# A change to a kernel

A Trainium2 kernel in raw Bass. Each change is traced through the code before it is run; then its result is given, and at the end why.

## The inputs

From the reference program:

~~~python
kernel_name = 'mk_conv_preact_d4_conv_nhwc768_r4_266d65'
~~~

The reference program's inputs, by name, type and shape:

~~~text
x: float32 [8, 32, 32, 192]
L0_conv_rope: float32 [1024, 32]
L0_conv_qkv_w: float32 [192, 576]
L0_conv_qkv_b: float32 [576]
L0_conv_proj_w: float32 [192, 192]
L0_conv_proj_b: float32 [192]
L1_conv_in_proj_w: float32 [192, 192]
L1_conv_conv_w: float32 [96, 1, 3, 3]
L1_conv_conv_b: float32 [96]
L1_conv_x_proj_w: float32 [4, 44, 96]
L1_conv_dt_projs_w: float32 [4, 96, 12]
L1_conv_dt_projs_b: float32 [4, 96]
L1_conv_A_logs: float32 [384, 16]
L1_conv_Ds: float32 [384]
L1_conv_out_norm_g: float32 [96]
L1_conv_out_norm_b: float32 [96]
L1_conv_out_proj_w: float32 [192, 96]
L2_conv_qkv_w: float32 [576, 192]
L2_conv_qkv_b: float32 [576]
L2_conv_proj_w: float32 [192, 192]
L2_conv_proj_b: float32 [192]
L2_conv_rel_pos_h: float32 [27, 16]
L2_conv_rel_pos_w: float32 [27, 16]
L3_conv_w_qkv: float32 [192, 576]
L3_conv_w_out: float32 [192, 192]
~~~

## The kernel

This version passes the check below. Parts that the changes do not touch are left out, as marked.

~~~python
from contextlib import ExitStack
import numpy as np
import concourse.bass as bass
from concourse import mybir
F32 = mybir.dt.float32
F32R = mybir.dt.float32r
BF16 = mybir.dt.bfloat16
ALU = mybir.AluOpType
ACT = mybir.ActivationFunctionType
AX = mybir.AxisListType
B, H, W, C = 8, 32, 32, 192
N = H * W
NH, HD = 12, 16
CP = 96
NC = C // CP
P = 128
NT = N // P
# ... lines 18 to 20 left out
HC = NH // NC
QR = 3 * HD
TWO = (2, 1)
THREE = (3, 2, 1)
BR = sum(THREE) * HD
DR = QR + 2 * W
VC = 32
VW = HD + 1
# ... lines 29 to 32 left out
KD, NS, R = 4, 16, 12
DB = P // NS
NG = CP // DB
# ... lines 36 to 40 left out
PARTS = {"A": 3, "C": 3, "D": 2}
JOB_OUT = {L: 16 * n for L, n in PARTS.items()}
HEAD_IN = {"A": 16 * 2 * len(THREE), "C": 16 * 2 * len(THREE), "D": 16 * 2 * len(TWO)}
MAX_IN = {"A": 16 * MB, "C": 16 * MB, "D": 16 * MR}
OUT_IN = 16 * 2 * NHF
BACK_IN = 16 * HC
# ... lines 47 to 49 left out
def constants():
# ... lines 51 to 56 left out
    for j in range(CP):
        d = j % HD
        if d < HD // 2:
            rot[j + HD // 2, j] = -1.0
        else:
            rot[j - HD // 2, j] = 1.0
# ... lines 63 to 73 left out
    spread = np.zeros((CP, NG, P), np.float32)
    for g in range(NG):
        spread[DB * g + p // NS, g, p] = 1.0
    c["spread"] = spread
# ... lines 78 to 82 left out
    lo[THREE[0] * HD:, 0] = -1.0
    lo[(THREE[0] + THREE[1]) * HD:, 1] = -1.0
    c["lorows"] = lo
    return c
LAYERS = ("A", "B", "C", "D")
ATTN = ("A", "C", "D")
BIASED = ("A", "C")
# ... lines 90 to 93 left out
        self.x_in = sem("x_in")
        self.x_done = sem("x_done")
        self.x_out = sem("x_out")
        self.stats = sem("stats")
        self.stat_sums = sem("stat_sums")
        self.sums_used = sem("sums_used")
        self.var = sem("var")
        self.rstd = sem("rstd")
        self.xn = sem("xn")
class HeadSignals:
    def __init__(self, sem):
        self.qk_ps = sem("qk_ps")
        self.top = sem("top")
        self.low = sem("low")
# ... lines 108 to 113 stand in the diff
        self.o_in = [sem(f"o_in{i}") for i in range(2)]
        self.rdn = sem("rdn")
        self.rd_out = sem("rd_out")
        self.rb_in = sem("rb_in")
        self.oc = [sem(f"oc{i}") for i in range(NC)]
        self.proj_ps = sem("proj_ps")
class LayerSignals:
    def __init__(self, sem, L):
        if L == "A":
            self.raw = sem(f"{L}_raw")
            self.rot_ps = sem(f"{L}_rot_ps")
            self.turned = sem(f"{L}_turned")
            self.cosine = sem(f"{L}_cosine")
            self.rotated = sem(f"{L}_rotated")
        if L != "D":
            self.rest = sem(f"{L}_rest")
# ... lines 130 to 141 left out
        self.heads = [sem(f"{L}_heads{i}") for i in range(NBUF)]
# ... lines 143 to 181 left out
def allocate(nc, ctx):
# ... lines 183 to 187 left out
    m.ring = ps("ring", [P, SLOTS, N])
    m.s1 = m.ring[:, 0, :].rearrange("p (a n) -> p a n", a=2)
    m.s2 = m.ring[:, 1:SLOTS, :]
# ... lines 191 to 207 left out
    for L in ATTN:
        m.w[L] = Space()
        m.w[L].qkv = sb(ctx, f"qkv_w{L}", [CP, NC, 3 * C])
        m.w[L].proj = sb(ctx, f"proj_w{L}", [CP, NC, C])
        if L in BIASED:
# ... lines 213 to 228 left out
    m.spread = sb(ctx, "spread", [CP, NG, P], F32R)
# ... lines 230 to 243 left out
    with ExitStack() as attn:
        m.vo = [sb(attn, f"vo{i}", [P, NT, NH * VW + VC - VW]) for i in range(2)]
# ... lines 246 to 250 left out
        m.rb = sb(attn, "rb", [CP, N])
        m.dn = [sb(attn, f"dn{i}", [NT * HC, P]) for i in range(NC)]
        m.rdn = [sb(attn, f"rdn{i}", [NT * HC, P]) for i in range(NC)]
        m.mx = [sb(attn, f"mx{i}", [P, NT]) for i in range(2)]
        m.nm = sb(attn, "nm", [NT, MR, P], F32R)
        m.nb = sb(attn, "nb", [NT, MB, P], BF16)
        m.nr = sb(attn, "nr", [NT, P])
# ... lines 258 to 265 left out
                m.rs = sb(rope, "rs", [CP, N])
# ... lines 267 to 288 left out
    m.qkd = nc.dram_tensor("qk_split", (2, 2, 2, C, N), F32, kind="Internal").ap()
    m.qkp = nc.dram_tensor("qk_parts", (2, 2, 3, C, N), BF16, kind="Internal").ap()
    m.xd = {L: nc.dram_tensor(f"x_{L}", (B, NC, CP, N), F32, kind="Internal").ap() for L in LAYERS[:-1]}
    m.far = nc.dram_tensor("far_rounded", (DR - QR, N), F32, kind="Internal").ap()
    m.near = nc.dram_tensor("near_rounded", (DR - QR + MR, N), F32, kind="Internal").ap()
    m.rd = nc.dram_tensor("reciprocals", (NC, NT * HC, P), F32, kind="Internal").ap()
    def sem(name):
        return ctx.enter_context(nc.semaphore(name))
# ... lines 297 to 309 left out
    m.s["B"] = ScanSignals(sem, "B")
    return m
def turns(L, img):
    return B * LAYERS.index(L) + img
def begin(eng, m, L):
    if L != LAYERS[0]:
        eng.wait_ge(m.i.x_out, 16 * turns(L, 0))
def load_image(sp, m, L, img, src):
    if img >= 1:
        sp.wait_ge(m.i.x_in, 16 * turns(L, img))
    if img >= 2:
        sp.wait_ge(m.i.x_out, 16 * (turns(L, img) - 1))
    sp.dma_start(m.x[img % 2][:], src[img:img + 1].rearrange("a c p n -> p (a c) n")).then_inc(m.i.x_in, 16)
def store_image(sp, m, L, img, dst):
    sp.wait_ge(m.i.x_done, NC * (turns(L, img) + 1))
    sp.dma_start(dst[img:img + 1].rearrange("a c p n -> p (a c) n"), m.x[img % 2][:]).then_inc(m.i.x_out, 16)
# ... lines 326 to 328 left out
def norm_moments(nc, m, turn):
    nc.vector.drain()
    for c in range(NC):
        nc.vector.bn_aggr(m.mv[:, c, :], m.gn[:, c, :, :])
    nc.vector.drain()
    nc.vector.tensor_tensor(m.gt[:], m.mv[:, :, 0], m.mv[:, :, 0], ALU.mult)
    nc.vector.drain()
    nc.vector.tensor_tensor(m.mv[:, :, 1], m.mv[:, :, 1], m.gt[:], ALU.add).then_inc(m.i.stats, 1)
def norm_variance(nc, dve, m, sums, turn):
    dve.wait_ge(m.i.stat_sums, turn + 1)
    nc.vector.tensor_copy(m.gs[:], sums.rearrange("p (c s) -> p c s", c=NC)).then_inc(m.i.sums_used, 1)
    nc.vector.drain()
    nc.vector.tensor_tensor(m.gt[:], m.gs[:, :, 0], m.gs[:, :, 0], ALU.mult)
    nc.vector.drain()
    nc.vector.tensor_tensor(m.gv[:], m.gs[:, :, 1], m.gt[:], ALU.subtract).then_inc(m.i.var, 1)
def norm_apply(nc, dve, m, x, turn):
    dve.wait_ge(m.i.rstd, turn + 1)
    for c in range(NC):
        nc.vector.tensor_scalar(m.xn[:, c, :], x[:, c, :], m.gs[:, c, 0:1], m.gr[:, c:c + 1],
                                ALU.subtract, ALU.mult).then_inc(m.i.xn, 1)
def norm_scalar(nc, act, m, turn):
    act.wait_ge(m.i.var, turn + 1)
    nc.scalar.activation(m.gl[:], m.gv[:], ACT.Ln, bias=m.eps[:, 0:1])
    nc.scalar.drain()
    nc.scalar.activation(m.gr[:], m.gl[:], ACT.Exp, scale=-0.5).then_inc(m.i.rstd, 1)
def norm_tensor(nc, pe, m, out, turn):
    pe.wait_ge(m.i.stats, turn + 1)
# ... lines 356 to 359 left out
SLOTS = 3
STEPS = {"A": NT, "C": NT, "D": NT // 2}
LEAD = {"A": 13, "C": 13, "D": 8}
# ... lines 363 to 365 left out
AHEAD = {"A": dict(norm=42, jobs=(48, 52, 60, 64), tokens=(54, 57)),
         "C": dict(norm=42, jobs=(48, 52, 58, 62), tokens=(54, 56)),
         "D": dict(norm=27, jobs=(32, 35, 38, 41), tokens=(34, 37))}
JOB_LAGS = {"A": dict(job=0, raw=0, rot=2, turn=2, cosine=2, sum=4, top=5, rest=6, mid=7, low=8, part=9),
            "C": dict(job=0, top=0, rest=0, mid=1, low=2, part=3),
            "D": dict(job=0, top=0, low=0, part=1)}
BEHIND = {"A": dict(reciprocal=21, back=21, spread=22, normal=22, proj=31),
          "C": dict(reciprocal=20, back=20, spread=21, normal=21, proj=29),
          "D": dict(reciprocal=13, back=13, spread=13, normal=13, proj=20)}
def per_image(L):
    return NH * STEPS[L]
def agenda(L):
    plan = {}
    def put(n, kind, img, i=0):
        plan.setdefault(n, []).append((kind, img, i))
    size, lead = per_image(L), LEAD[L]
    ahead, behind = AHEAD[L], BEHIND[L]
    for img in range(B):
        start = size * (img - 1)
        for c in range(NC):
            put(start + ahead["norm"] + c, "statistics", img, c)
        put(start + ahead["norm"] + 1, "moments", img)
        put(start + ahead["norm"] + 3, "sums", img)
        put(start + ahead["norm"] + 4, "apply", img)
        for i, n in enumerate(ahead["jobs"]):
            for kind, lag in JOB_LAGS[L].items():
                put(start + n + lag, kind, img, i)
        for i, n in enumerate(ahead["tokens"]):
            put(start + n, "tokens", img, i)
        for c, end in ((0, size * img + lead + 7 * STEPS[L] - behind["reciprocal"]), (1, size * (img + 1))):
# ... lines 396 to 403 stand in the diff
def spans(L):
    if L == "D":
        keys = [(W * min(max(FR * t - WIN // 2, 0), H - KROWS), W * KROWS) for t in range(NT)]
        queries = [(P * min(max(t - 1, 0), NT - 3), 3 * P) for t in range(NT)]
    else:
        keys = queries = [(0, N)] * NT
    return keys, queries
def relatives(L, n):
    h, left = divmod(n + 4, STEPS[L])
    return [(h, left)] if L == "C" and 0 <= h < NH * B and left < 2 else []
def maxima_ready(L, n):
    return n % STEPS[L] == 0 and 0 < n <= per_image(L) * B
def ring(L):
    units, plan = [], agenda(L)
    total, lead = per_image(L) * B, LEAD[L]
    for n in turns_of(L, plan):
        for unit in plan.get(n, []):
            if unit[0] in ("sums", "job", "rot", "tokens", "proj"):
# ... lines 422 to 426 left out
        if maxima_ready(L, n):
            units.append(("maxima", n // STEPS[L] - 1))
# ... lines 429 to 431 left out
def slots(L):
    return {unit: i % SLOTS for i, unit in enumerate(ring(L))}
def by_image(ap, axis):
    return ap.rearrange("p (c r) -> p r c", r=H) if axis else ap.rearrange("p (r c) -> p r c", r=H)
def attn_tensor(nc, pe, m, L):
    s, a, w = m.s[L], m.a, m.w[L]
    keys, queries = spans(L)
    steps, total, lead = STEPS[L], per_image(L) * B, LEAD[L]
    images, heads = B * ATTN.index(L), NH * B * ATTN.index(L)
    units, plan = ring(L), agenda(L)
    place = {unit: i for i, unit in enumerate(units)}
    begin(pe, m, L)
    def claim(unit):
        i = place[unit]
        if i >= SLOTS:
            old = units[i - SLOTS]
            if old[0] == "scores":
                pe.wait_ge(s.mx_used, old[1] + 1)
# ... lines 450 to 456 stand in the diff
                pe.wait_ge(m.i.sums_used, turns(L, old[1]) + 1)
            elif old[0] == "tokens":
                pe.wait_ge(a.v_used, 2 * (images + old[1]) + old[2] + 1)
            elif old[0] == "rot":
                pe.wait_ge(s.turned, 4 * old[1] + old[2] + 1)
            elif old[0] == "proj":
                pe.wait_ge(m.i.x_done, NC * turns(L, old[1]) + old[2] + 1)
            elif L == "A":
                pe.wait_ge(s.raw, 4 * old[1] + old[2] + 1)
            elif L == "C":
                pe.wait_ge(s.rest, 4 * old[1] + old[2] + 1)
            else:
                pe.wait_ge(a.low, 4 * (images + old[1]) + old[2] + 1)
        return m.ring[:, i % SLOTS, :]
    def job(img, i):
        which, c = JOBS[i]
        out = claim(("job", img, i))
        if i == 0:
            pe.wait_ge(m.i.xn, NC * (turns(L, img) + 1))
# ... lines 476 to 498 left out
    def project(img, c):
        out = claim(("proj", img, c))
        for kc in range(NC):
            if c == 0:
                pe.wait_ge(a.oc[kc], images + img + 1)
            src = m.ocm[:, kc, :] if kc else m.ocn[:]
            for f in range(NHF):
                last = nc.tensor.matmul(out[0:CP, f * HF:(f + 1) * HF], w.proj[:, kc, c * CP:(c + 1) * CP],
                                        src[:, f * HF:(f + 1) * HF], start=kc == 0, stop=kc == NC - 1)
        last.then_inc(a.proj_ps, 1)
    def arrived(h):
        pe.wait_ge(s.heads[h % NBUF], HEAD_IN[L] * (h // NBUF + 1))
# ... lines 511 to 520 left out
    def scores(n):
        h, i = divmod(n, steps)
        out = claim(("scores", n))
        u = h % NBUF
        if i == 0:
# ... lines 526 to 529 left out
            if h == 0 and L == "D":
                pe.wait_ge(m.rows_in, ROWS_IN)
        for f in range(2):
            if L == "D":
# ... lines 534 to 537 left out
            else:
                q, half = slice(i * P, (i + 1) * P), slice(f * HF, (f + 1) * HF)
                last = nc.tensor.matmul(out[:, half], m.qb[u][0:BR, q], m.kb[u][0:BR, half],
                                        start=True, stop=L == "A")
# ... lines 542 to 544 left out
    def maxima(h):
        out = claim(("maxima", h))
        pe.wait_ge(s.mx_used, steps * (h + 1))
        nc.tensor.transpose(out[0:NT, 0:P], m.mx[h % 2][:], m.ident[:]).then_inc(a.mt, 1)
    def weights(g):
        h, i = divmod(g, steps)
# ... lines 551 to 554 left out
        for f in range(2):
            if L == "D":
# ... lines 557 to 560 left out
            else:
                k, half = slice(i * P, (i + 1) * P), slice(f * HF, (f + 1) * HF)
                last = nc.tensor.matmul(out[:, half], m.kb[u][:, k], m.qb[u][:, half], start=True, stop=L == "A")
# ... lines 564 to 566 left out
    def seen_by(parity, f):
        return [t for t in range(parity, NT, 2) if queries[t][0] < (f + 1) * HF and sum(queries[t]) > f * HF]
    def values(h, i):
        unit = steps * h + (i if L == "D" else 2 * i + 1)
        img, head = divmod(h, NH)
        pe.wait_ge(s.pt, unit + 1)
        if i == 0:
            if heads + h >= 2:
                pe.wait_ge(a.os, heads + h - 1)
            pe.wait_ge(a.v_used, 2 * (images + img + 1))
        for parity in range(2):
            t = 2 * i + parity
            q0, nq = queries[t]
            pt = m.pt[unit % PTB][:, parity * nq:(parity + 1) * nq] if L == "D" else m.pt[(unit - 1 + parity) % PTB]
# ... lines 581 to 587 left out
        last.then_inc(s.pt_used, 1 if L == "D" else 2)
    for n in turns_of(L, plan):
        for kind, img, i in plan.get(n, []):
            if kind == "sums":
                norm_tensor(nc, pe, m, claim((kind, img, i))[0:CP, 0:2 * NC], turns(L, img))
# ... lines 593 to 598 left out
            if kind == "proj":
# ... lines 600 to 604 left out
        if maxima_ready(L, n):
            maxima(n // steps - 1)
        g = n - lead
        if L != "D" and g % 2 == 1 and 3 <= g <= total + 1:
            values(*divmod(g // 2 - 1, steps // 2))
        if 0 <= g < total:
            weights(g)
        if L == "D" and 1 <= g <= total:
            values(*divmod(g - 1, steps))
def attn_scalar(nc, act, m, L):
    s, a, w = m.s[L], m.a, m.w[L]
    steps, total, lead = STEPS[L], per_image(L) * B, LEAD[L]
    images, heads = B * ATTN.index(L), NH * B * ATTN.index(L)
    slot, plan = slots(L), agenda(L)
    _, queries = spans(L)
    begin(act, m, L)
    def biased(out, img, i):
        which, c = JOBS[i]
        nc_bias = w.qkb[:, 2 * which + c:2 * which + c + 1]
        return nc.scalar.activation(out, m.ring[0:CP, slot[("job", img, i)], :], ACT.Identity, bias=nc_bias, scale=1.0)
    def raw(img, i):
        act.wait_ge(a.qk_ps, 4 * (images + img) + i + 1)
        if 4 * img + i >= 2:
            act.wait_ge(a.low, 4 * (images + img) + i - 1)
        biased(m.raw[i % 2][:], img, i).then_inc(s.raw, 1)
    def top(img, i):
# ... lines 631 to 633 left out
        if L == "A":
            act.wait_ge(s.rotated, 4 * img + i + 1)
            nc.scalar.activation(m.part[i % 2][:, 0, :], m.raw[i % 2][:], ACT.Copy).then_inc(a.top, 1)
        if L == "C":
            act.wait_ge(a.qk_ps, 4 * (images + img) + i + 1)
            biased(m.part[i % 2][:, 0, :], img, i).then_inc(a.top, 1)
        if L == "D":
            act.wait_ge(a.qk_ps, 4 * (images + img) + i + 1)
            nc.scalar.activation(m.hi[i % 2][:], m.ring[0:CP, slot[("job", img, i)], :], ACT.Copy).then_inc(a.top, 1)
    def mid(img, i):
        act.wait_ge(s.rest, 4 * img + i + 1)
        nc.scalar.activation(m.part[i % 2][:, 1, :], m.raw[i % 2][:], ACT.Copy).then_inc(s.mid, 1)
    def tokens(img, i):
        act.wait_ge(a.v_ps, 2 * (images + img) + i + 1)
        if img >= 2:
            act.wait_ge(s.pt_used, per_image(L) * (img - 1))
        for f in range(2):
            t = VTILES * i + 2 * f
            dst = m.vo[img % 2][:, t:t + 2, 0:NH * VW].rearrange("p a (h d) -> p a h d", h=NH)[:, :, :, 0:HD]
            psum = m.ring[:, slot[("tokens", img, i)], f * HF:f * HF + 2 * C]
            last = nc.scalar.activation(dst, psum.rearrange("p (a h d) -> p a h d", a=2, h=NH), ACT.Copy)
        last.then_inc(a.v_used, 1)
    def relative(h, axis):
        act.wait_ge(s.rq_ps, 2 * h + axis + 1)
        nc.scalar.activation(m.rq[h % NBUF][axis * H:(axis + 1) * H, :].rearrange("p (r c) -> p r c", r=H),
                             by_image(m.ring[0:H, slot[("relative", h, axis)], :], axis), ACT.Copy).then_inc(s.rq_hi, 1)
    def weights(g):
# ... lines 661 to 663 left out
        ps, pt = m.ring[:, slot[("weights", g)], :], m.pt[g % PTB][:]
        if L == "D":
# ... lines 666 to 668 left out
        nc.scalar.activation(pt, ps, ACT.Exp, scale=1.0 if L == "C" else HD ** -0.5).then_inc(s.pt, 1)
    def outputs(h):
        act.wait_ge(s.pt_used, steps * (h + 1))
        if heads + h >= 2:
            act.wait_ge(a.os, heads + h - 1)
        nc.scalar.activation(m.odd[h % 2][:], m.px[64:P, h % 2, :], ACT.Copy).then_inc(a.odd, 1)
    for n in turns_of(L, plan):
        for kind, img, i in plan.get(n, []):
            if kind == "sums":
                norm_scalar(nc, act, m, turns(L, img))
# ... lines 679 to 691 left out
        if g % steps == 1 and steps < g <= total + 1:
            outputs(g // steps - 1)
def attn_vector(nc, dve, m, L):
    s, a, w = m.s[L], m.a, m.w[L]
    steps, total, lead = STEPS[L], per_image(L) * B, LEAD[L]
    images, heads = B * ATTN.index(L), NH * B * ATTN.index(L)
    slot, plan = slots(L), agenda(L)
    keys, _ = spans(L)
    begin(dve, m, L)
    dve.wait_ge(m.rows_out, 32)
    for i in range(2):
        nc.vector.memset(m.vo[i][:], 1.0)
    if L != "D":
        for u in range(NBUF):
            nc.vector.memset(m.kb[u][BR:BR + MB, :], 1.0)
    if L == "A":
        dve.wait_ge(m.rope_in, 32)
    def turn(img, i):
        dve.wait_ge(s.rot_ps, 4 * img + i + 1)
        nc.vector.tensor_tensor(m.rs[:], m.ring[0:CP, slot[("rot", img, i)], :], m.sin[:], ALU.mult) \
            .then_inc(s.turned, 1)
    def total_of(img, i):
        dve.wait_ge(s.turned, 4 * img + i + 1)
        dve.wait_ge(s.cosine, 4 * img + i + 1)
        nc.vector.tensor_tensor(m.raw[i % 2][:], m.raw[i % 2][:], m.rs[:], ALU.add).then_inc(s.rotated, 1)
    def rest(img, i):
        which, c = JOBS[i]
        dve.wait_ge(a.top, 4 * (images + img) + i + 1)
        raw, hi = m.raw[i % 2][:], m.part[i % 2][:, 0, :]
        if L == "A":
            nc.vector.tensor_tensor(raw, raw, hi, ALU.subtract).then_inc(s.rest, 1)
        else:
            nc.vector.scalar_tensor_tensor(raw, m.ring[0:CP, slot[("job", img, i)], :],
                                           w.qkb[:, 2 * which + c:2 * which + c + 1], hi,
                                           ALU.add, ALU.subtract).then_inc(s.rest, 1)
    def low(img, i):
        if L == "D":
            dve.wait_ge(a.top, 4 * (images + img) + i + 1)
            nc.vector.tensor_tensor(m.lo[i % 2][:], m.ring[0:CP, slot[("job", img, i)], :],
                                    m.hi[i % 2][:].bitcast(F32), ALU.subtract).then_inc(a.low, 1)
        else:
            dve.wait_ge(s.mid, 4 * img + i + 1)
            nc.vector.tensor_tensor(m.part[i % 2][:, 2, :], m.raw[i % 2][:], m.part[i % 2][:, 1, :],
                                    ALU.subtract).then_inc(a.low, 1)
    def relative(h, axis):
# ... lines 737 to 740 left out
        nc.vector.tensor_tensor(lo, by_image(m.ring[0:H, slot[("relative", h, axis)], :], axis), hi,
                                ALU.subtract).then_inc(s.rq, 1)
    def scores(n):
        h, i = divmod(n, steps)
        dve.wait_ge(s.s_ps, n + 1)
        if i == 0 and heads + h >= 2:
            dve.wait_ge(a.mt, heads + h - 1)
        ps = m.ring[:, slot[("scores", n)], :]
        if L == "D":
            out = m.mx[h % 2][:, 2 * i:2 * i + 2]
            ps = ps.rearrange("p (a n) -> p a n", a=2)[:, :, 0:keys[0][1]]
        else:
            out = m.mx[h % 2][:, i:i + 1]
        nc.vector.tensor_reduce(out, ps, AX.X, ALU.max).then_inc(s.mx_used, 1)
    def negated(h):
        dve.wait_ge(a.mt, heads + h + 1)
# ... lines 757 to 771 stand in the diff
            nc.vector.tensor_tensor(m.nb[:, 2, :], m.nr[:], m.nb[:, 1, :], ALU.subtract).then_inc(a.nm, 1)
    def outputs(h):
        dve.wait_ge(a.odd, heads + h + 1)
        if heads + h >= 2:
            dve.wait_ge(a.o_in[h % 2], OUT_IN * ((heads + h) // 2))
        nc.vector.tensor_tensor(m.os[h % 2][:], m.px[0:64, h % 2, :], m.odd[h % 2][:], ALU.add).then_inc(a.os, 1)
    def reciprocal(img, c):
        for p in range(2):
            dve.wait_ge(a.o_in[p], OUT_IN * (heads + NH * img + HC * (c + 1)) // 2)
        if images + img:
            dve.wait_ge(a.rd_out, 16 * (NC * (images + img - 1) + c + 1))
        nc.vector.reciprocal(m.rdn[c][:], m.dn[c][:]).then_inc(a.rdn, 1)
    def residual(img, c):
        x = m.x[img % 2][:, c, :]
        dve.wait_ge(a.proj_ps, NC * (images + img) + c + 1)
        psum = m.ring[0:CP, slot[("proj", img, c)], :]
        if L in BIASED:
            nc.vector.scalar_tensor_tensor(x, psum, w.pb[:, c:c + 1], x, ALU.add, ALU.add).then_inc(m.i.x_done, 1)
# ... lines 790 to 795 stand in the diff
            if kind == "statistics":
                if i == 0:
                    dve.wait_ge(m.i.x_in, 16 * (turns(L, img) + 1))
# ... lines 799 to 822 stand in the diff
            negated(n // steps - 1)
# ... lines 824 to 830 stand in the diff
    if L == "A":
        pool.wait_ge(m.rope_in, 32)
    def cosine(img, i):
        raw = m.raw[i % 2][:]
# ... lines 835 to 840 stand in the diff
        dst = m.ocm[:, c, :] if c else m.ocn[:]
        nc.gpsimd.tensor_tensor(dst, m.ocm[:, c, :], m.rb[:], ALU.mult).then_inc(a.oc[c], 1)
    for n in turns_of(L, plan):
        for kind, img, i in plan.get(n, []):
            if kind == "cosine":
# ... lines 846 to 852 stand in the diff
    plan = agenda(L)
    begin(sp, m, L)
    load_image(sp, m, L, 0, x_from)
    if B > 1:
        load_image(sp, m, L, 1, x_from)
    if L == "A":
        sp.dma_start(m.cos[:], d["cos"]).then_inc(m.rope_in, 16)
        sp.dma_start(m.sin[:], d["sin"]).then_inc(m.rope_in, 16)
    if L == "D":
        for u in range(NBUF):
            sp.dma_start(m.qs[u][QR:DR, :].bitcast(F32), m.far).then_inc(m.rows_in, 16)
            sp.dma_start(m.ks[u][QR:DR + MR, :].bitcast(F32), m.near).then_inc(m.rows_in, 16)
    def part(img, i):
        which, c = JOBS[i]
        rows = slice(c * CP, (c + 1) * CP)
        sp.wait_ge(a.low, 4 * (images + img) + i + 1)
        for p in range(PARTS[L]):
            if L == "D":
                src = (m.hi, m.lo)[p][i % 2][:].bitcast(F32)
                sp.dma_start(m.qkd[img % 2, which, p, rows, :], src).then_inc(s.stored[i % 2], 16)
            else:
                sp.dma_start(m.qkp[img % 2, which, p, rows, :], m.part[i % 2][:, p, :]).then_inc(s.stored[i % 2], 16)
    def load(h, jobs):
        u, row = h % NBUF, h % NH * HD
        for i in range(2):
            sp.wait_ge(s.stored[i], JOB_OUT[L] * (jobs // 2))
        if L == "D":
            sides, src, counts = (m.qs, m.ks), m.qkd, TWO
        else:
            sides, src, counts = (m.qb, m.kb), m.qkp, THREE
        for side in range(2):
            r = 0
            for p, n in enumerate(counts):
                to = sides[side][u][r * HD:(r + n) * HD, :]
                if side == 0:
                    parts = src[h // NH % 2, side, 0:n, row:row + HD, :]
                else:
                    parts = src[h // NH % 2, side, p:p + 1, row:row + HD, :].broadcast_to([n, HD, N])
                if L == "D":
                    to = to.bitcast(F32)
                sp.dma_start(to, parts).then_inc(s.heads[u], 16)
                r += n
    def maxima(h):
        sp.wait_ge(a.nm, heads + h + 1)
        u = h % NBUF
        for r in range(MR if L == "D" else MB):
            if L == "D":
                dst, src = m.qs[u][DR + r:DR + r + 1, :].bitcast(F32), m.nm[:, r, :].bitcast(F32)
            else:
                dst, src = m.qb[u][BR + r:BR + r + 1, :], m.nb[:, r, :]
            sp.dma_start(dst.rearrange("r (t n) -> r t n", t=NT), src).then_inc(s.nm_in, 16)
    def store(h):
        img, head = divmod(h, NH)
        c, i = divmod(head, HC)
        sp.wait_ge(a.os, heads + h + 1)
        if i == 0 and images + img:
            if c == 0:
                sp.wait_ge(a.oc[0], images + img)
            else:
                sp.wait_ge(a.proj_ps, NC * (images + img))
        for f in range(NHF):
            total_row = m.os[h % 2][32 * f + HD:32 * f + HD + 1, :].rearrange("r (t n) -> r t n", t=NT // 2)
            rows = slice(NT * i + NT // 2 * f, NT * i + NT // 2 * (f + 1))
            sp.dma_start(m.dn[c][rows, :], total_row).then_inc(a.o_in[h % 2], 16)
# ... lines 917 to 934 stand in the diff
            if kind == "part":
                part(img, i)
                jobs += 1
# ... lines 938 to 957 stand in the diff
PER = NG // BANDS
ORDER = [PER * band + v for v in range(PER) for band in range(BANDS)]
def scan_order(ap, k):
    return ap[:, ::-1] if k >= 2 else ap
def steps_of(ap, k, f0, f1):
    if k % 2 == 0:
        return scan_order(ap, k)[:, f0 * HF:f1 * HF]
    columns = ap.rearrange("p (h w) -> p w h", h=H)
    if k >= 2:
        columns = columns[:, ::-1, ::-1]
    return columns[:, f0 * W // 2:f1 * W // 2, :]
def scan_image_tensor(nc, pe, m, b):
    s = m.s["B"]
    turn = turns("B", b)
    norm_tensor(nc, pe, m, m.px[0:CP, 1, 0:2 * NC], turn)
    pe.wait_ge(m.i.xn, NC * turn + NC)
# ... lines 974 to 986 left out
    def spread_dt(i):
# ... lines 988 to 994 left out
        for f in range(NHF):
            for part in range(2):
                last = nc.tensor.matmul(m.s2[:, i % 2, f * HF:(f + 1) * HF], m.spread[:, ORDER[j], :],
                                        m.dth[k % 2][:, part, f * HF:(f + 1) * HF], start=part == 0, stop=part == 1)
        last.then_inc(s.dt_ps, 1)
    def spread_du(i, halves):
# ... lines 1001 to 1003 left out
        for f in halves:
            for part in range(2):
                last = nc.tensor.matmul(m.s1[:, f, :], m.spread[:, ORDER[j], :],
# ... lines 1007 to 1031 left out
    for i in range(TILES):
# ... lines 1033 to 1041 left out
        elif k + 1 < KD and j < 4:
# ... lines 1043 to 1046 left out
        elif k + 1 < KD and j < 6:
# ... lines 1048 to 1051 left out
        elif i + 1 < TILES:
# ... lines 1053 to 1075 left out
def scan_image_scalar(nc, act, m, b):
    s = m.s["B"]
    norm_scalar(nc, act, m, turns("B", b))
# ... lines 1079 to 1094 left out
    def exponent(k):
        turn = KD * b + k
        act.wait_ge(s.mag, turn + 1)
        nc.scalar.activation(m.t1[:], m.t1[:], ACT.Exp, scale=-1.0).then_inc(s.ex, 1)
        act.wait_ge(s.ex, turn + 1)
        nc.scalar.activation(m.t0[:], m.t1[:], ACT.Copy, bias=1.0).then_inc(s.ex1, 1)
    def logarithm(k):
        turn = KD * b + k
        act.wait_ge(s.ex1, turn + 1)
# ... lines 1104 to 1127 left out
    for i in range(TILES):
# ... lines 1129 to 1135 left out
        elif k + 1 < KD and j < 4:
            copy_b(k + 1, j - 2)
        elif k + 1 < KD and j < 6:
# ... lines 1139 to 1151 left out
    nc.scalar.drain()
    nc.scalar.activation(m.t0[:], m.t0[:], ACT.Exp, scale=-0.5).then_inc(s.rln, 1)
def scan_image_vector(nc, dve, m, b):
    s = m.s["B"]
    turn, x = turns("B", b), m.x[b % 2]
    dve.wait_ge(m.i.x_in, 16 * turn + 16)
    for c in range(NC):
        norm_statistics(nc, m, x, c)
    norm_moments(nc, m, turn)
    norm_variance(nc, dve, m, m.px[0:CP, 1, 0:2 * NC], turn)
    norm_apply(nc, dve, m, x, turn)
# ... lines 1163 to 1167 left out
    nc.vector.drain()
    dve.wait_ge(s.xh, b + 1)
    acc = m.t0[:].rearrange("p (h w) -> p h w", h=H)
    nc.vector.tensor_scalar(acc, m.pad[:, 0:H, 0:W], m.convw[:, 0:1], m.convb[:, 0:1], ALU.mult, ALU.add)
    for a in range(1, 9):
        nc.vector.drain()
        last = nc.vector.scalar_tensor_tensor(acc, m.pad[:, a // 3:a // 3 + H, a % 3:a % 3 + W],
                                              m.convw[:, a:a + 1], acc, ALU.mult, ALU.add)
    last.then_inc(s.u_conv, 1)
    dve.wait_ge(s.z_gate, b + 1)
    nc.vector.tensor_tensor(m.zs[:], m.s2[0:CP, 1, :], m.zs[:], ALU.mult).then_inc(s.z_used, 1)
    dve.wait_ge(s.u_gate, b + 1)
    nc.vector.tensor_tensor(m.u[:], m.t0[:], m.t1[:], ALU.mult).then_inc(s.u, 1)
    def correct(k):
        dve.wait_ge(s.ln, KD * b + k + 1)
        dve.wait_ge(s.relu, KD * b + k + 1)
        nc.vector.scalar_tensor_tensor(m.t0[:], m.t0[:], 1.0, m.t1[:], ALU.subtract, ALU.subtract)
    def tail(k):
        nc.vector.drain()
        nc.vector.tensor_tensor(m.du[:], m.du[:], m.t0[:], ALU.subtract)
    def floor(k):
        nc.vector.drain()
        nc.vector.scalar_tensor_tensor(m.du[:], m.t1[:], 0.5, m.du[:], ALU.mult, ALU.max)
    def softplus(k):
        nc.vector.drain()
        nc.vector.tensor_tensor(m.dt[:], m.dt[:], m.du[:], ALU.add).then_inc(s.soft, 1)
    def scaled(k):
        nc.vector.drain()
# ... lines 1196 to 1198 left out
        nc.vector.tensor_tensor(du, dt, steps_of(m.u[:], k, 0, 2), ALU.mult).then_inc(s.soft, 1)
    def low_dt(k):
        dve.wait_ge(s.dt_hi, KD * b + k + 1)
        nc.vector.tensor_tensor(m.dth[k % 2][:, 1, :], m.dt[:], m.dth[k % 2][:, 0, :].bitcast(F32), ALU.subtract) \
            .then_inc(s.dt_lo, 1)
    def low_du(k):
        dve.wait_ge(s.du_hi, KD * b + k + 1)
        nc.vector.tensor_tensor(m.duh[k % 2][:, 1, :], m.du[:], m.duh[k % 2][:, 0, :].bitcast(F32), ALU.subtract) \
            .then_inc(s.du_lo, 1)
    def input_term(i):
# ... lines 1209 to 1214 left out
        nc.vector.tensor_tensor(m.hs[i % HSS][:], flat(m.s1[:]), m.brep[k % 2][:], ALU.mult).then_inc(s.bt, 1)
# ... lines 1216 to 1218 left out
    for i in range(TILES):
# ... lines 1220 to 1224 left out
        nc.vector.tensor_tensor_scan(m.hs[i % HSS][:], m.s2[:, i % 2, :], m.hs[i % HSS][:], 0.0,
                                     ALU.mult, ALU.add).then_inc(s.h, 1)
# ... lines 1227 to 1241 left out
    nc.vector.drain()
    dve.wait_ge(s.mean_ps, b + 1)
    nc.vector.tensor_tensor(m.t1[:], m.t0[:], s1, ALU.subtract)
    nc.vector.drain()
    nc.vector.tensor_tensor(m.dt[:], m.t1[:], m.t1[:], ALU.mult).then_inc(s.sq, 1)
    dve.wait_ge(s.rln, b + 1)
    nc.vector.tensor_tensor(m.t1[:], m.t1[:], m.t0[:], ALU.mult)
    nc.vector.drain()
    nc.vector.tensor_scalar(m.t1[:], m.t1[:], m.lng[:, 0:1], m.lnb[:, 0:1], ALU.mult, ALU.add)
    nc.vector.drain()
    nc.vector.tensor_tensor(m.du[:], m.t1[:], m.zs[:], ALU.mult).then_inc(s.yz, 1)
# ... lines 1253 to 1256 left out
def scan_image_pool(nc, pool, m, b):
    s = m.s["B"]
    for i in range(TILES):
# ... lines 1260 to 1265 left out
        nc.gpsimd.tensor_tensor(m.hc[i % HCS][:], m.hs[i % HSS][:], m.crep[k % 2][:], ALU.mult).then_inc(s.hc, 1)
# ... lines 1267 to 1282 left out
def scan_sync(nc, sp, m):
    begin(sp, m, "B")
    load_image(sp, m, "B", 0, m.xd["A"])
    for b in range(B):
        if b + 1 < B:
            load_image(sp, m, "B", b + 1, m.xd["A"])
        store_image(sp, m, "B", b, m.xd["B"])
def build(nc, d, out):
    ctx = ExitStack()
    nc.disable_value_cache = True
    with ctx:
# ... lines 1294 to 1296 left out
        def _(sp):
            loads = [(m.ident[:], d["ident"]), (m.group[:], d["group"]), (m.mean[:], d["mean"]),
# ... lines 1299 to 1301 left out
                     (m.spread_in[:], d["spread"]),
# ... lines 1303 to 1306 left out
                     (m.lnb[:], d["ln_b"])]
            for L in ATTN:
                loads += [(m.w[L].qkv[:], d[f"qkv_w{L}"]), (m.w[L].proj[:], d[f"proj_w{L}"])]
                if L in BIASED:
                    loads += [(m.w[L].qkb[:], d[f"qk_b{L}"]), (m.w[L].pb[:], d[f"proj_b{L}"]),
                              (m.w[L].vb[:], d[f"v_b{L}"])]
            for i in range(2):
                loads += [(m.rel_in[i][r * HD:(r + 1) * HD], d[("rel_h", "rel_w")[i]]) for r in range(BR // HD)]
            for dst, src in loads:
                sp.dma_start(dst, src).then_inc(m.const_in, 16)
            assert len(loads) == CONSTANTS
            sp.wait_ge(m.rounded, 2)
            sp.dma_start(m.far, m.far_rows[:].bitcast(F32)).then_inc(m.rows_out, 16)
# ... lines 1320 to 1329 stand in the diff
            nc.vector.memset(m.eps[:], 1e-5)
            dve.wait_ge(m.const_in, 16 * CONSTANTS)
            nc.vector.tensor_scalar(m.arow[:], m.arow[:], A_LOG_MAX, None, ALU.min).then_inc(m.a_log, 1)
            nc.vector.tensor_copy(m.hot[:], m.hot_in[:])
            nc.vector.tensor_copy(m.far_rows[:], m.far_in[:]).then_inc(m.rounded, 1)
            nc.vector.tensor_copy(m.near_rows[:], m.near_in[:]).then_inc(m.rounded, 1)
            nc.vector.tensor_copy(m.spread[:], m.spread_in[:])
            dve.wait_ge(m.wdt_ps, 1)
            nc.vector.tensor_copy(m.wdt[:], m.px[0:CP, 0, 0:KD * CP].rearrange("p (k c) -> p k c", k=KD))
            dve.wait_ge(m.vb_ps, 1)
            for i, L in enumerate(BIASED):
                nc.vector.tensor_tensor(m.w[L].pb[:], m.px[0:CP, 1, NC * i:NC * (i + 1)], m.w[L].pb[:], ALU.add)
            nc.vector.tensor_scalar(m.w["C"].qkb[:, 2:4], m.w["C"].qkb[:, 2:4], HD ** -0.5, None, ALU.mult)
            nc.vector.tensor_scalar(m.w["C"].qkv[:, :, C:2 * C], m.w["C"].qkv[:, :, C:2 * C], HD ** -0.5, None,
                                    ALU.mult)
            nc.vector.tensor_reduce(m.gt[:, 0:1], m.dskip[:], AX.X, ALU.add)
            nc.vector.drain()
            nc.vector.tensor_scalar(m.diag[:], m.ident[0:CP, 0:CP], m.gt[:, 0:1], None, ALU.mult)
            dve.wait_ge(m.a_exp, 1)
            nc.vector.tensor_scalar(m.arow[:], m.arow[:], -1.0, None, ALU.mult)
            for i, rel in enumerate((m.relh, m.relw)):
                v = m.rel_in[i][:]
                for step in range(2):
                    nc.vector.tensor_copy(rel[:], v)
                    nc.vector.drain()
                    nc.vector.scalar_tensor_tensor(v, rel[:], m.lorows[:, step:step + 1], v, ALU.mult, ALU.add)
                    nc.vector.drain()
                nc.vector.tensor_copy(rel[:], v)
            nc.vector.drain().then_inc(m.const_ready, 1)
            attn_vector(nc, dve, m, "A")
            scan_vector(nc, dve, m)
            attn_vector(nc, dve, m, "C")
            attn_vector(nc, dve, m, "D")
        @block.scalar
        def _(act):
# ... lines 1365 to 1368 left out
            attn_scalar(nc, act, m, "A")
            scan_scalar(nc, act, m)
            attn_scalar(nc, act, m, "C")
            attn_scalar(nc, act, m, "D")
        @block.tensor
        def _(pe):
# ... lines 1375 to 1378 left out
            last.then_inc(m.wdt_ps, 1)
            for i, L in enumerate(BIASED):
                for c in range(NC):
                    for kc in range(NC):
                        last = nc.tensor.matmul(m.px[0:CP, 1, NC * i + c:NC * i + c + 1],
                                                m.w[L].proj[:, kc, c * CP:(c + 1) * CP], m.w[L].vb[:, kc:kc + 1],
                                                start=kc == 0, stop=kc == NC - 1)
            last.then_inc(m.vb_ps, 1)
            pe.wait_ge(m.const_ready, 1)
            attn_tensor(nc, pe, m, "A")
            scan_tensor(nc, pe, m)
            attn_tensor(nc, pe, m, "C")
            attn_tensor(nc, pe, m, "D")
# ... lines 1392 to 1401 stand in the diff
    d = dict(constants())
    d["x"] = i["x"].reshape(B, N, NC, CP).transpose(0, 2, 3, 1)
    rope = i["L0_conv_rope"].reshape(N, 2, HD).transpose(1, 2, 0)
    d["sin"], d["cos"] = np.tile(rope[0], (CP // HD, 1)), np.tile(rope[1], (CP // HD, 1))
    d["qkv_wA"], d["proj_wA"] = chunks(i["L0_conv_qkv_w"]), chunks(i["L0_conv_proj_w"])
    d["qkv_wC"], d["proj_wC"] = chunks(i["L2_conv_qkv_w"].T), chunks(i["L2_conv_proj_w"].T)
    d["qkv_wD"], d["proj_wD"] = chunks(i["L3_conv_w_qkv"]), chunks(i["L3_conv_w_out"])
    for L, n in (("A", "L0"), ("C", "L2")):
        qkv_b = i[f"{n}_conv_qkv_b"]
        d[f"v_b{L}"] = qkv_b[2 * C:3 * C].reshape(NC, CP).T
        d[f"qk_b{L}"] = qkv_b[0:2 * C].reshape(4, CP).T
        d[f"proj_b{L}"] = i[f"{n}_conv_proj_b"].reshape(NC, CP).T
    at = np.arange(H)[:, None] - np.arange(H)[None, :] + H - 1
# ... lines 1415 to 1443 left out
~~~

## The check

Each version is built for the chip and then run in the instruction-level simulator with its race detector on. The run must end, and the outputs must be finite and agree with the reference within bounds. A version can fail by a data race, a semaphore race, a deadlock, NaN or inf, wrong values, a read of memory that it has not written, or a refusal by the build. The simulator fills memory that was never written with NaN and refuses most reads of bytes that still belong to an earlier tile.

## Change 1, to the kernel above

~~~diff
--- before.py
+++ after.py
@@ -108,6 +108,7 @@
         self.v_ps = sem("v_ps")
         self.v_used = sem("v_used")
         self.mt = sem("mt")
+        self.mt_used = sem("mt_used")
         self.nm = sem("nm")
         self.odd = sem("odd")
         self.os = sem("os")
@@ -396,8 +397,8 @@
             for kind in ("reciprocal", "back", "spread", "normal"):
                 put(end + behind[kind], kind, img, c)
         for c in range(NC):
-            put(size * (img + 1) + behind["proj"] + c, "proj", img, c)
-        put(size * (img + 1) + behind["proj"] + 2, "leave", img)
+            put(size * (img + 1) + behind["proj"] + 2 * c, "proj", img, c)
+        put(size * (img + 1) + behind["proj"] + 3, "leave", img)
     return plan
 def turns_of(L, plan):
     return range(min(plan), max(plan) + 1)
@@ -450,7 +451,7 @@
             elif old[0] == "weights":
                 pe.wait_ge(s.pt, old[1] + 1)
             elif old[0] == "maxima":
-                pe.wait_ge(a.nm, heads + old[1] + 1)
+                pe.wait_ge(a.mt_used, heads + old[1] + 1)
             elif old[0] == "relative":
                 pe.wait_ge(s.rq, 2 * old[1] + old[2] + 1)
             elif old[0] == "sums":
@@ -757,15 +758,16 @@
         if h >= 1:
             dve.wait_ge(s.nm_in, MAX_IN[L] * h)
         mt = m.ring[0:NT, slot[("maxima", h)], 0:P]
+        nc.vector.tensor_scalar(m.nr[:], mt, -1.0, None, ALU.mult).then_inc(a.mt_used, 1)
+        nc.vector.drain()
         if L == "D":
-            nc.vector.tensor_scalar(m.nm[:, 0, :], mt, -1.0, None, ALU.mult)
+            nc.vector.tensor_copy(m.nm[:, 0, :], m.nr[:])
             nc.vector.drain()
-            nc.vector.scalar_tensor_tensor(m.nm[:, 1, :], mt, -1.0, m.nm[:, 0, :].bitcast(F32),
-                                           ALU.mult, ALU.subtract).then_inc(a.nm, 1)
+            nc.vector.tensor_tensor(m.nm[:, 1, :], m.nr[:], m.nm[:, 0, :].bitcast(F32), ALU.subtract).then_inc(a.nm, 1)
         else:
-            nc.vector.tensor_scalar(m.nb[:, 0, :], mt, -1.0, None, ALU.mult)
+            nc.vector.tensor_copy(m.nb[:, 0, :], m.nr[:])
             nc.vector.drain()
-            nc.vector.scalar_tensor_tensor(m.nr[:], mt, -1.0, m.nb[:, 0, :], ALU.mult, ALU.subtract)
+            nc.vector.tensor_tensor(m.nr[:], m.nr[:], m.nb[:, 0, :], ALU.subtract)
             nc.vector.drain()
             nc.vector.tensor_copy(m.nb[:, 1, :], m.nr[:])
             nc.vector.drain()
@@ -790,6 +792,17 @@
         else:
             nc.vector.tensor_tensor(x, psum, x, ALU.add).then_inc(m.i.x_done, 1)
     for n in turns_of(L, plan):
+        for kind, img, i in plan.get(n, []):
+            if kind == "sums":
+                norm_variance(nc, dve, m, m.ring[0:CP, slot[(kind, img, i)], 0:2 * NC], turns(L, img))
+            if kind == "turn":
+                turn(img, i)
+            if kind == "rest" and L == "C":
+                rest(img, i)
+            if kind == "low" and L == "D":
+                low(img, i)
+            if kind == "proj":
+                residual(img, i)
         if 0 <= n < total:
             scores(n)
         for kind, img, i in plan.get(n, []):
@@ -799,24 +812,18 @@
                 norm_statistics(nc, m, m.x[img % 2], i)
             if kind == "moments":
                 norm_moments(nc, m, turns(L, img))
-            if kind == "sums":
-                norm_variance(nc, dve, m, m.ring[0:CP, slot[(kind, img, i)], 0:2 * NC], turns(L, img))
             if kind == "apply":
                 if img:
                     dve.wait_ge(a.v_ps, 2 * (images + img))
                 norm_apply(nc, dve, m, m.x[img % 2], turns(L, img))
-            if kind == "turn":
-                turn(img, i)
             if kind == "sum":
                 total_of(img, i)
-            if kind == "rest":
+            if kind == "rest" and L == "A":
                 rest(img, i)
-            if kind == "low":
+            if kind == "low" and L != "D":
                 low(img, i)
             if kind == "reciprocal":
                 reciprocal(img, i)
-            if kind == "proj":
-                residual(img, i)
         for h, axis in relatives(L, n):
             relative(h, axis)
         if maxima_ready(L, n):
@@ -824,7 +831,7 @@
         g = n - lead
         if g % steps == 2 and steps < g <= total + 2:
             outputs(g // steps - 1)
-def attn_pool(nc, pool, m, L):
+def attn_pool(nc, pool, m, L, x_from, x_to):
     s, a = m.s[L], m.a
     images, plan = B * ATTN.index(L), agenda(L)
     begin(pool, m, L)
@@ -835,6 +842,16 @@
         pool.wait_ge(s.rot_ps, 4 * img + i + 1)
         nc.gpsimd.tensor_tensor(raw, raw, m.cos[:], ALU.mult).then_inc(s.cosine, 1)
     def normal(img, c):
+        pool.wait_ge(a.rdn, NC * (images + img) + c + 1)
+        nc.gpsimd.dma_start(m.rd[c], m.rdn[c][:]).then_inc(a.rd_out, 16)
+        pool.wait_ge(a.rd_out, 16 * (NC * (images + img) + c + 1))
+        if c == 1:
+            pool.wait_ge(a.oc[0], images + img + 1)
+        elif images + img:
+            pool.wait_ge(a.oc[1], images + img)
+        for i in range(HC):
+            src = m.rd[c:c + 1, NT * i:NT * (i + 1), :].rearrange("c t n -> c (t n)").broadcast_to([HD, N])
+            nc.gpsimd.dma_start(m.rb[HD * i:HD * (i + 1), :], src).then_inc(a.rb_in, 16)
         pool.wait_ge(a.rb_in, BACK_IN * (NC * (images + img) + c + 1))
         if c == 0 and images + img:
             pool.wait_ge(a.proj_ps, NC * (images + img))
@@ -846,7 +863,11 @@
                 cosine(img, i)
             if kind == "normal":
                 normal(img, i)
-def attn_sync(nc, sp, m, L, x_from, x_to, d):
+            if kind == "leave":
+                store_image(nc.gpsimd, m, L, img, x_to)
+                if img + 2 < B:
+                    load_image(nc.gpsimd, m, L, img + 2, x_from)
+def attn_sync(nc, sp, m, L, x_from, d):
     s, a = m.s[L], m.a
     steps, total, lead = STEPS[L], per_image(L) * B, LEAD[L]
     images, heads = B * ATTN.index(L), NH * B * ATTN.index(L)
@@ -917,18 +938,6 @@
         for f in range(NHF):
             o = m.os[h % 2][32 * f:32 * f + HD, :]
             sp.dma_start(m.ocm[HD * i:HD * (i + 1), c, f * HF:(f + 1) * HF], o).then_inc(a.o_in[h % 2], 16)
-    def back(img, c):
-        sp.wait_ge(a.rdn, NC * (images + img) + c + 1)
-        sp.dma_start(m.rd[c], m.rdn[c][:]).then_inc(a.rd_out, 16)
-    def spread(img, c):
-        sp.wait_ge(a.rd_out, 16 * (NC * (images + img) + c + 1))
-        if c == 1:
-            sp.wait_ge(a.oc[0], images + img + 1)
-        elif images + img:
-            sp.wait_ge(a.oc[1], images + img)
-        for i in range(HC):
-            src = m.rd[c:c + 1, NT * i:NT * (i + 1), :].rearrange("c t n -> c (t n)").broadcast_to([HD, N])
-            sp.dma_start(m.rb[HD * i:HD * (i + 1), :], src).then_inc(a.rb_in, 16)
     jobs = 0
     for n in turns_of(L, plan):
         for kind, img, i in plan.get(n, []):
@@ -938,20 +947,12 @@
                 if img == 0 and i == 1:
                     for h in range(NBUF):
                         load(h, jobs)
-            if kind == "back":
-                back(img, i)
-            if kind == "spread":
-                spread(img, i)
-            if kind == "leave":
-                store_image(sp, m, L, img, x_to)
-                if img + 2 < B:
-                    load_image(sp, m, L, img + 2, x_from)
-        if maxima_ready(L, n):
-            maxima(n // steps - 1)
         h, left = divmod(n - lead, steps)
         if left == 0 and 1 <= h and h - 1 + NBUF < NH * B:
             sp.wait_ge(s.st_ps, steps * h)
             load(h - 1 + NBUF, jobs)
+        if maxima_ready(L, n):
+            maxima(n // steps - 1)
         if left == 2 and 1 <= h <= NH * B:
             store(h - 1)
 TILES = KD * NG
@@ -1320,10 +1321,10 @@
             sp.dma_start(m.near, m.near_rows[:].bitcast(F32)).then_inc(m.rows_out, 16)
             sp.wait_ge(m.const_ready, 1)
             sp.wait_ge(m.rows_out, 32)
-            attn_sync(nc, sp, m, "A", d["x"], m.xd["A"], d)
+            attn_sync(nc, sp, m, "A", d["x"], d)
             scan_sync(nc, sp, m)
-            attn_sync(nc, sp, m, "C", m.xd["B"], m.xd["C"], d)
-            attn_sync(nc, sp, m, "D", m.xd["C"], out, d)
+            attn_sync(nc, sp, m, "C", m.xd["B"], d)
+            attn_sync(nc, sp, m, "D", m.xd["C"], d)
             sp.wait_ge(m.i.x_out, 16 * len(LAYERS) * B)
         @block.vector
         def _(dve):
@@ -1392,10 +1393,10 @@
         @block.gpsimd
         def _(pool):
             pool.wait_ge(m.const_ready, 1)
-            attn_pool(nc, pool, m, "A")
+            attn_pool(nc, pool, m, "A", d["x"], m.xd["A"])
             scan_pool(nc, pool, m)
-            attn_pool(nc, pool, m, "C")
-            attn_pool(nc, pool, m, "D")
+            attn_pool(nc, pool, m, "C", m.xd["B"], m.xd["C"])
+            attn_pool(nc, pool, m, "D", m.xd["C"], out)
 def chunks(a):
     return a.reshape(NC, CP, -1).transpose(1, 0, 2)
 def layout(i):
~~~

### Trace

1. The hunks in order.
- `HeadSignals` gains `mt_used`.
- `agenda`: proj at `behind["proj"] + 2*c`, leave at `+3`.
- PE `claim`: a "maxima" slot is reclaimed on `a.mt_used` instead of `a.nm`.
- DVE `negated`: one PSUM read into `m.nr`, then SBUF-only splits into `m.nm` or `m.nb`.
- DVE loop: sums, turn, rest (C), low (D) and proj now precede `scores(n)`.
- `attn_pool`: takes `x_from, x_to`; `normal` absorbs `back` and `spread` (`m.rd`, `m.rb`, `rd_out`, `rb_in`); "leave" stores and loads `m.x`.
- `attn_sync`: loses those, and `load` precedes `maxima`.
- Call sites follow.

2. `mt_used`. `tensor_scalar(m.nr[:], mt, -1.0, ...).then_inc(a.mt_used, 1)` is now the only read of the ring slot in `negated`. The increment sits on that engine instruction, so it fires on completion. `m.a` spans the layers: in layer C `heads` = 96, so head 0 waits for 97 after 96 increments in A. D begins at 192. One increment per head in both branches matches this. The slot is free exactly when the wait passes.

3. Does anything still read the transpose after the increment? In D, `tensor_copy(m.nm[:, 0, :], m.nr[:])` and the subtract read `m.nr` and `m.nm`. In A and C the copies read `m.nr` and `m.nb`. No PSUM operand is left, so the question closes.

4. Read-after-write in `negated`. The Trainium skill's Vector page warns that the per-op flush does not make a same-engine read safe. A drain stands between nr and the first copy, between the copy and the subtract, and between each later pair. Is the new first write of `m.nr` safe against the previous head's last read? For h >= 1, `s.nm_in >= MAX_IN[L]*h` needs the DMAs that SP issued after `a.nm` of head h-1, and that increment is on the last reader. For h = 0 of C, the whole of A lies before `begin`. Buffer `m.nr` is [NT, P], allocated in the attention stack without a layer condition, so D has it. The values are unchanged: -mt rounded, then -mt minus the rounded part.

5. DVE order against PE. `ring` appends the plan units first in each turn, with maxima later. A claim waits for the unit three back. C at n = 29 (image 0's proj 0, at 96+29 = 125): 125+4 = 129 = 16*8+1, so a relative falls there too. Units include proj, relative, scores and weights. A claim three after proj waits for `x_done`. DVE runs `residual` at the head of the turn, so it waits for no score that PE has yet to issue. The exact order of the relative is left out; the residual comes first in any case.

6. Can the early waits close a cycle?
- C: `rest` at lag 0 waits for `a.top`, ACT's top at lag 0, which waits for `qk_ps` of the job PE claims at the same turn. The job's claim needs older units, drained at earlier turns.
- A: `turn` at lag 2 needs `rot_ps`. Rot follows raw by two turns.
- D: `low` at lag 0 needs top at lag 0.
- sums at 45 (A) need moments at 43.

All point backward. ACT and PE detail lines are left out, but the printed loops handle plan kinds before scores or weights.

7. Buffers touched by the reorder. `turn` writes `m.rs`, which `total_of` reads. A jobs at 48, 52, 60, 64 give turns at 50, 54, 62, 66 and sums at 52, 56, 64, 68. No turn shares an n with a sum, and they alternate as before. `total_of` still waits for `s.turned`. Each remaining kind is run once: rest is C in the first loop and A in the second; low is D in the first, A and C in the second; nothing is dropped or doubled.

8. Agenda numbers. A: image 0 proj at 96+31 = 127 and 129, leave at 130. Image 2 statistics are at 96+42 = 138. C: leave 96+32, statistics 96+42. D: size 48, leave 48+23 = 71, statistics 48+27 = 75. The load is issued before DVE needs `x_in`. The next normal for c=0 (A: 96+13+56-21+22 = 166) comes after both projections, and it also waits for `proj_ps`. Last image: max(plan) includes its leave.

9. Pool `normal`. `a.rdn >= 2I+c+1` comes from DVE's reciprocal, one turn earlier in A and C and the same turn in D. Reciprocal waits for SP stores and an earlier `rd_out`, never for this normal. Then rd is written, `rd_out` is waited in full, and the broadcasts into `m.rb` are issued. The DMA page says that only the completion count orders a dependent DMA, and that wait is present. Is `m.rb` still being read? For c=1, `oc[0] >= I+1` covers the previous multiply; for c=0, `oc[1] >= I` does. Those increments are on Pool's earlier multiplies, so no self-deadlock. `m.rd[c]` rewritten for the next image: its readers finished, since Pool waited for `BACK_IN*(...)`.

10. Removed SP blocks. Did `store` lean on them? A new write to `m.dn[0]` follows `a.oc[0] >= I`, which now implies rdn, hence the reciprocal's read. Writes to `m.dn[1]` and `m.ocm[:,1]` follow `proj_ps`, which follows `oc[1]`. Head 0 of the next image overwrites `ocm[:,0]` before proj, but proj reads `ocn` for kc = 0. Closed.

11. Image traffic. SP loads images 0 and 1. Pool at leave(0) waits for `x_done >= 2*(t+1)`, stores, waits for `x_in >= 16*(t+2)` and `x_out >= 16*(t+1)`, then loads image 2. So the store has landed before `m.x[0]` is overwritten, and one load is in flight at a time. Images 6 and 7 have no load after them: their stores may overlap, but after A the next waiter is `begin`, asking for the full 16*8. Both increments must land. SP resumes in B after that same wait, so SP's and Pool's increments on `x_in` and `x_out` never mix in an ambiguous count. Does x_out from Pool also cover SP's transfers? Their completions reach PE or DVE through `heads`, `nm_in` and `o_in` before `x_done`.

12. Legality. The gpsimd DMAs are F32 to F32 between DRAM and SBUF, without transpose. The skill's limits on GpSimd include PSUM and transposes, neither present. 192 rows of 4 KiB per image is small. The Trainium skill does not say that one semaphore may not serve both DMA paths; its warning about two DMAs in flight on one semaphore is met by step 11.

13. SP swap of `load` and `maxima`. A and C: 13 mod 8 = 5, so they never fall on one n. D: at n = 4h+8, `load` waits for `st_ps >= 4h`, which PE reaches at n = 4h+7. The delayed call is `maxima(h+1)`, whose transpose is only at 4h+8, and the weights up to there need maxima no later than h-1. DVE `negated(h+1)` needs `maxima(h)`, already issued. No cycle.

14. Weighing. Every relaxed wait has a direct replacement and every new blocking wait looks backward in the agenda. The riskiest new access is Pool's load over `m.x[img % 2]`, closed by `wait_ge(m.i.x_out, 16 * (turns(L, img) - 1))`. Remaining doubt lies in the left-out PE and ACT lines and the mixed DMA paths on `x_in` and `x_out`. The forecast is a pass.

Verdict before the run: it passes the check (chance of passing: 86 in 100).

### Result

The version failed with a data race.

~~~text
RaceCondition: Single-core race (core 0)
WRITE(rs) without proper synchronization with prior op READ(rs) which is DVE instruction #45, but this WRITE is only synchronized with DVE instructions through #44.
Prior Instruction I-5519 : DVE TensorTensor wait:S[A_cosine]>=1 out=[dt.float32@raw0_set:[[1024, 96], [1, 1024]]] in=[dt.float32@raw0_set:[[1024, 96], [1, 1024]], dt.float32@rs_set:[[1024, 96], [1, 1024]]] op=AluOpType.add  update:S[A_rotated]++1
Current Instruction I-5521 : DVE TensorTensor wait:S[A_rot_ps]>=2 out=[dt.float32@rs_set:[[1024, 96], [1, 1024]]] in=[dt.float32@ring_set+1024:[[3072, 96], [1, 1024]], dt.float32@sin_set:[[1024, 96], [1, 1024]]] op=AluOpType.mult  update:S[A_turned]++1
~~~

## Trying a fix

The message names image 0 of layer A. The prior READ(rs), DVE instruction #45, is I-5519, `total_of(0, 0)`: it waits for `A_cosine` >= 1 and increments `A_rotated`. The WRITE(rs), I-5521, is `turn(0, 1)`, waiting for `A_rot_ps` >= 2; its ordering reaches only #44. `turn` 1 falls at 52+2 = 54, as does `rest` 0 at 48+6. Formerly `rest` 0 ran first; its wait for `a.top` implied ACT's wait for `s.rotated` >= 1, hence the sum. Moving `turn` into the head loop lost that cover. Job 3 repeats it: `turn` at 66, `rest` 2 at 66. A repair must order each `turn` after the preceding sum. Waiting for `s.rotated` inside `turn` does so directly and keeps the early position; the other moved kinds carry their own producer waits.

~~~diff
--- before.py
+++ after.py
@@ -709,4 +709,6 @@
         dve.wait_ge(m.rope_in, 32)
     def turn(img, i):
+        if 4 * img + i:
+            dve.wait_ge(s.rotated, 4 * img + i)
         dve.wait_ge(s.rot_ps, 4 * img + i + 1)
         nc.vector.tensor_tensor(m.rs[:], m.ring[0:CP, slot[("rot", img, i)], :], m.sin[:], ALU.mult) \
~~~

One `s.rotated` increment follows each sum, and `turn` number 4*img+i comes after exactly that many sums in DVE order. The new wait is therefore reachable and proves that the last read of `m.rs` has completed, for every job and image. No deadlock arises, since the sum is already issued. The failure came early, so later faults may have been hidden: Pool's transfers sharing `x_in` and `x_out` with SP, or a left-out line. Their counts appear ordered, so a pass is likely. Chance of passing: 83 in 100.

The patched version stopped with an error in the simulator.

~~~text
RuntimeError: Attempt to update semaphore #110 x_in in software dma but it must start at 0 and instead its value is 32
~~~

### A second try, on top of the first

The race on `m.rs` no longer shows; a fault that it hid does. The message says that a software DMA tried to update `x_in` while it held 32. `attn_sync` loads images 0 and 1 from SP, giving 2 * 16 = 32. At "leave" of image 0, Pool's `load_image` waits for exactly those 32 and then adds its own increment through gpsimd. The Trainium skill's DMA page asks for a dedicated semaphore, 0 at first DMA use. The added `load_image(nc.gpsimd, ...)` set it off. The same slip sits in `x_out`: Pool stores in A, C and D, SP in B. A repair must give each semaphore one DMA path. Returning only "leave" to SP does so for both; split semaphores would rewrite every wait. `rd_out` and `rb_in` are Pool's alone and stay there.

~~~diff
--- before.py
+++ after.py
@@ -834,5 +834,5 @@
         if g % steps == 2 and steps < g <= total + 2:
             outputs(g // steps - 1)
-def attn_pool(nc, pool, m, L, x_from, x_to):
+def attn_pool(nc, pool, m, L):
     s, a = m.s[L], m.a
     images, plan = B * ATTN.index(L), agenda(L)
@@ -866,9 +866,5 @@
             if kind == "normal":
                 normal(img, i)
-            if kind == "leave":
-                store_image(nc.gpsimd, m, L, img, x_to)
-                if img + 2 < B:
-                    load_image(nc.gpsimd, m, L, img + 2, x_from)
-def attn_sync(nc, sp, m, L, x_from, d):
+def attn_sync(nc, sp, m, L, x_from, x_to, d):
     s, a = m.s[L], m.a
     steps, total, lead = STEPS[L], per_image(L) * B, LEAD[L]
@@ -950,4 +946,8 @@
                     for h in range(NBUF):
                         load(h, jobs)
+            if kind == "leave":
+                store_image(sp, m, L, img, x_to)
+                if img + 2 < B:
+                    load_image(sp, m, L, img + 2, x_from)
         h, left = divmod(n - lead, steps)
         if left == 0 and 1 <= h and h - 1 + NBUF < NH * B:
@@ -1324,8 +1324,8 @@
             sp.wait_ge(m.const_ready, 1)
             sp.wait_ge(m.rows_out, 32)
-            attn_sync(nc, sp, m, "A", d["x"], d)
+            attn_sync(nc, sp, m, "A", d["x"], m.xd["A"], d)
             scan_sync(nc, sp, m)
-            attn_sync(nc, sp, m, "C", m.xd["B"], d)
-            attn_sync(nc, sp, m, "D", m.xd["C"], d)
+            attn_sync(nc, sp, m, "C", m.xd["B"], m.xd["C"], d)
+            attn_sync(nc, sp, m, "D", m.xd["C"], out, d)
             sp.wait_ge(m.i.x_out, 16 * len(LAYERS) * B)
         @block.vector
@@ -1396,8 +1396,8 @@
         def _(pool):
             pool.wait_ge(m.const_ready, 1)
-            attn_pool(nc, pool, m, "A", d["x"], m.xd["A"])
+            attn_pool(nc, pool, m, "A")
             scan_pool(nc, pool, m)
-            attn_pool(nc, pool, m, "C", m.xd["B"], m.xd["C"])
-            attn_pool(nc, pool, m, "D", m.xd["C"], out)
+            attn_pool(nc, pool, m, "C")
+            attn_pool(nc, pool, m, "D")
 def chunks(a):
     return a.reshape(NC, CP, -1).transpose(1, 0, 2)
~~~

Every increment of `x_in` and `x_out` now comes from SP, while `rd_out` and `rb_in` start at 0 and come from Pool. The new risk is SP blocking on `x_done` at "leave": the second projection is one turn earlier in every layer, and the parts, loads and maxima it needs are issued by then, so no cycle is seen. The reciprocal traffic on Pool and the left-out lines remain the doubt, the simulator having reached past the first normals of image 0. A pass is likely. Chance of passing: 85 in 100.

The patched version passed the check.

The two runs confirm both repairs in the simulator (the patched version was not run on a chip). The patch cures both faults: the `s.rotated` wait orders each reuse of `m.rs`, and SP alone increments `x_in` and `x_out`. It gives up the part of the change that put "leave" on Pool. Separate Pool semaphores with recounted waits would be another place to mend. For `x_out` the second try said too much with "the same slip": Pool's first store, in layer A, finds it at 0, so it does not meet the case in the message. SP's stores in B between Pool's in A and C would still break the rule of a dedicated semaphore, and no run shows whether the simulator stops on that.

## Why change 1 failed

The rule comes from the first message: a DVE instruction that overwrites a buffer which it does not itself read needs an observed completion of DVE's earlier read of it. Before the change `rest` carried it, through `dve.wait_ge(a.top, ...)` and ACT's `act.wait_ge(s.rotated, 4 * img + i + 1)`. Without `rest` in between, `rot_ps` leads back to `raw(1)`, which for index 1 waits for no `a.low`. PE's lines for `rot` are left out; that nothing else covers the add is shown by the message, which finds order only through #44.

The second rule comes from the second message and the DMA page: a semaphore that a software DMA increments is dedicated to that use and is 0 at its first DMA. Ordered increments do not meet it. Before the change every image transfer was issued by SP, so no software DMA touched these semaphores.

On a chip harm from the `m.rs` overwrite is unlikely: the skill gives an in-order queue and the Vector page, before the next op, "last input consumed"; its measured hazards are read-after-write.

The trace in hindsight. Step 7 failed. It asked the right question about `m.rs`, then closed it with "No turn shares an n with a sum, and they alternate as before". That shows issue order only; it assumed that DVE program order makes the overwrite safe for the checker. Its other closing line, that `total_of` waits for `s.turned`, guards the read after the write, not the next write after the read. Listing `rest` at 54, 58, 66, 70 beside `turn` at 50, 54, 62, 66 would have shown two coincidences whose order the split loops reverse.

Step 12 failed too. It held the shared semaphore harmless because step 11 had ordered the transfers. The order of increments was the wrong test: the value of `x_in` at Pool's first load had to be asked, and step 11 had already written it down as `x_in >= 16*(t+2)`. Step 14 did list the mixed DMA paths as a doubt, but did not resolve it.

Step 6 looked at `turn` only for deadlock. Step 14's "Every relaxed wait has a direct replacement" is therefore false: this order was lost by reordering, without any wait call being deleted. Step 5 miswrites its turn as "n = 29"; the turn is 125. Step 4 applied drains to same-engine hazards in `negated`, but the same care was not given to `rs`.

To carry over. When blocks are reordered within one engine's stream, list for each moved write of a single buffer the wait or drain that made the previous read's completion known, including those inside the blocks it now overtakes. Agenda entries that fall on the same turn are where such an order flips. When a DMA moves to GpSimd, list every other increment of its semaphore, give the software DMAs a semaphore of their own, and check that its value is 0 at the first of them.
